# bf16 one-hot and transpose in the attention edge phase; deeper software pipeline and a Pool-side scale in the fusion phase

A Trainium2 kernel in raw Bass, reviewed for correctness before it was run.

## The reference

~~~python
import numpy as np
import jax
import jax.numpy as jnp
def _softmax(x, axis=-1):
    return jax.nn.softmax(x, axis=axis)
def _gelu(x):
    return jax.nn.gelu(x, approximate=True)
def _silu(x):
    return jax.nn.silu(x)
def _sigmoid(x):
    return jax.nn.sigmoid(x)
def _layernorm(x, axis=-1, eps=1e-05):
    m = jnp.mean(x, axis=axis, keepdims=True)
    v = jnp.var(x, axis=axis, keepdims=True)
    return (x - m) / jnp.sqrt(v + eps)
def _scatter_add(tgt, idx, src, axis=0):
    return tgt.at[idx].add(src)
def _segment_sum(src, seg, n):
    return jax.ops.segment_sum(src, seg, n)
kernel_name = 'mk_gnn_preln_d2_gnn_r8_438256'
def setup_inputs(seed: int=0):
    np.random.seed(seed)
    _w = jnp.asarray
    def _rec_inputs():
        import jax
        import jax.numpy as jnp
        _gk = jax.random.key(seed)
        x = -8.776e-05 + 1 * jax.random.normal(jax.random.fold_in(_gk, 1), (6250, 512), jnp.float32)
        _s = jax.random.randint(jax.random.fold_in(_gk, 2), (50000,), 0, 6250, jnp.int32)
        _d = jax.random.randint(jax.random.fold_in(_gk, 3), (50000,), 0, 6250, jnp.int32)
        _loop = jnp.arange(6250, dtype=jnp.int32)
        src = jnp.concatenate([_s, _d, _loop])
        dst = jnp.concatenate([_d, _s, _loop])
        _o = jnp.argsort(dst, stable=True)
        src = src[_o]
        dst = dst[_o]
        edge_type_4 = jax.random.randint(jax.random.fold_in(_gk, 12), (106250,), 0, 4, jnp.int32)
        return (x, src, dst, edge_type_4)
    x, src, dst, edge_type_4 = _rec_inputs()
    def _L0_gnn_setup():
        import jax, jax.numpy as jnp
        import numpy as np
        N = 1250
        E = 20000
        DIM = 512
        R = 4
        EPS = 1e-05
        def layer_norm(h, w, b):
            mu = jnp.mean(h, axis=-1, keepdims=True)
            var = jnp.mean((h - mu) ** 2, axis=-1, keepdims=True)
            return (h - mu) * jax.lax.rsqrt(var + EPS) * w + b
        key = jax.random.key(seed)
        ks = jax.random.split(key, 12)
        s = 0.02
        inp = {'x': jax.random.normal(ks[0], (N, DIM), dtype=jnp.float32), 'edge_index': jax.random.randint(ks[1], (2, E), 0, N, dtype=jnp.int64), 'edge_type': jax.random.randint(ks[2], (E,), 0, R, dtype=jnp.int64), 'self_W': jax.random.normal(ks[3], (DIM, DIM), dtype=jnp.float32) * s, 'self_b': jnp.zeros((DIM,), dtype=jnp.float32), 'rel_W': jax.random.normal(ks[4], (R, DIM, DIM), dtype=jnp.float32) * s, 'rel_b': jnp.zeros((R, DIM), dtype=jnp.float32), 'ln1_w': jnp.ones((DIM,), dtype=jnp.float32), 'ln1_b': jnp.zeros((DIM,), dtype=jnp.float32), 'W1': jax.random.normal(ks[5], (DIM, 2 * DIM), dtype=jnp.float32) * s, 'b1': jnp.zeros((2 * DIM,), dtype=jnp.float32), 'W2': jax.random.normal(ks[6], (2 * DIM, DIM), dtype=jnp.float32) * s, 'b2': jnp.zeros((DIM,), dtype=jnp.float32), 'ln2_w': jnp.ones((DIM,), dtype=jnp.float32), 'ln2_b': jnp.zeros((DIM,), dtype=jnp.float32)}
        return inp
    _L0_gnn_all = _L0_gnn_setup()
    _L0_gnn_in = {k: v for k, v in _L0_gnn_all.items() if k in ('self_W', 'self_b', 'rel_W', 'rel_b', 'ln1_w', 'ln1_b', 'W1', 'b1', 'W2', 'b2', 'ln2_w', 'ln2_b')}
    del _L0_gnn_all
    def _L1_gnn_setup():
        import jax, jax.numpy as jnp
        import numpy as np
        N_NODES = 6250
        N_EDGES = 100000
        IN_DIM = 512
        HIDDEN = 512
        HEADS = 4
        C_HEAD = HIDDEN // (2 * HEADS)
        NEG_SLOPE = 0.2
        BN_EPS = 1e-05
        def gat_conv(x, src, dst, W, att_src, att_dst, bias):
            N = x.shape[0]
            h = jnp.einsum('nd,dhc->nhc', x, W)
            a_s = jnp.sum(h * att_src, axis=-1)
            a_d = jnp.sum(h * att_dst, axis=-1)
            e = jax.nn.leaky_relu(a_s[src] + a_d[dst], NEG_SLOPE)
            m = jax.ops.segment_max(e, dst, num_segments=N)
            m = jnp.where(jnp.isfinite(m), m, 0.0)
            ex = jnp.exp(e - m[dst])
            denom = jax.ops.segment_sum(ex, dst, num_segments=N)
            alpha = ex / (denom[dst] + 1e-16)
            out = jax.ops.segment_sum(alpha[:, :, None] * h[src], dst, num_segments=N)
            return out.reshape(N, HEADS * C_HEAD) + bias
        key = jax.random.key(seed)
        ks = jax.random.split(key, 12)
        glorot = lambda k, shape, fan: jax.random.normal(k, shape, jnp.float32) * np.sqrt(2.0 / fan)
        inp = {'x': jax.random.normal(ks[0], (N_NODES, IN_DIM), jnp.float32), 'edge_index': jax.random.randint(ks[1], (2, N_EDGES), 0, N_NODES, dtype=jnp.int32).astype(jnp.int64), 'W_f': glorot(ks[2], (IN_DIM, HEADS, C_HEAD), IN_DIM), 'att_src_f': glorot(ks[3], (HEADS, C_HEAD), C_HEAD), 'att_dst_f': glorot(ks[4], (HEADS, C_HEAD), C_HEAD), 'bias_f': jnp.zeros((HEADS * C_HEAD,), jnp.float32), 'W_b': glorot(ks[5], (IN_DIM, HEADS, C_HEAD), IN_DIM), 'att_src_b': glorot(ks[6], (HEADS, C_HEAD), C_HEAD), 'att_dst_b': glorot(ks[7], (HEADS, C_HEAD), C_HEAD), 'bias_b': jnp.zeros((HEADS * C_HEAD,), jnp.float32), 'W_fuse': glorot(ks[8], (HIDDEN, HIDDEN), HIDDEN), 'b_fuse': jnp.zeros((HIDDEN,), jnp.float32), 'bn_gamma': jnp.ones((HIDDEN,), jnp.float32), 'bn_beta': jnp.zeros((HIDDEN,), jnp.float32)}
        return inp
    _L1_gnn_all = _L1_gnn_setup()
    _L1_gnn_in = {k: v for k, v in _L1_gnn_all.items() if k in ('W_f', 'att_src_f', 'att_dst_f', 'bias_f', 'W_b', 'att_src_b', 'att_dst_b', 'bias_b', 'W_fuse', 'b_fuse', 'bn_gamma', 'bn_beta')}
    del _L1_gnn_all
    return {'x': x, 'src': src, 'dst': dst, 'edge_type_4': edge_type_4, 'L0_gnn_self_W': _L0_gnn_in['self_W'], 'L0_gnn_self_b': _L0_gnn_in['self_b'], 'L0_gnn_rel_W': _L0_gnn_in['rel_W'], 'L0_gnn_rel_b': _L0_gnn_in['rel_b'], 'L0_gnn_ln1_w': _L0_gnn_in['ln1_w'], 'L0_gnn_ln1_b': _L0_gnn_in['ln1_b'], 'L0_gnn_W1': _L0_gnn_in['W1'], 'L0_gnn_b1': _L0_gnn_in['b1'], 'L0_gnn_W2': _L0_gnn_in['W2'], 'L0_gnn_b2': _L0_gnn_in['b2'], 'L0_gnn_ln2_w': _L0_gnn_in['ln2_w'], 'L0_gnn_ln2_b': _L0_gnn_in['ln2_b'], 'L1_gnn_W_f': _L1_gnn_in['W_f'], 'L1_gnn_att_src_f': _L1_gnn_in['att_src_f'], 'L1_gnn_att_dst_f': _L1_gnn_in['att_dst_f'], 'L1_gnn_bias_f': _L1_gnn_in['bias_f'], 'L1_gnn_W_b': _L1_gnn_in['W_b'], 'L1_gnn_att_src_b': _L1_gnn_in['att_src_b'], 'L1_gnn_att_dst_b': _L1_gnn_in['att_dst_b'], 'L1_gnn_bias_b': _L1_gnn_in['bias_b'], 'L1_gnn_W_fuse': _L1_gnn_in['W_fuse'], 'L1_gnn_b_fuse': _L1_gnn_in['b_fuse'], 'L1_gnn_bn_gamma': _L1_gnn_in['bn_gamma'], 'L1_gnn_bn_beta': _L1_gnn_in['bn_beta']}
def reference(x, src, dst, edge_type_4, L0_gnn_self_W, L0_gnn_self_b, L0_gnn_rel_W, L0_gnn_rel_b, L0_gnn_ln1_w, L0_gnn_ln1_b, L0_gnn_W1, L0_gnn_b1, L0_gnn_W2, L0_gnn_b2, L0_gnn_ln2_w, L0_gnn_ln2_b, L1_gnn_W_f, L1_gnn_att_src_f, L1_gnn_att_dst_f, L1_gnn_bias_f, L1_gnn_W_b, L1_gnn_att_src_b, L1_gnn_att_dst_b, L1_gnn_bias_b, L1_gnn_W_fuse, L1_gnn_b_fuse, L1_gnn_bn_gamma, L1_gnn_bn_beta):
    import jax
    import jax.numpy as jnp
    def _L0_gnn_ref(x, edge_index, edge_type, self_W, self_b, rel_W, rel_b, ln1_w, ln1_b, W1, b1, W2, b2, ln2_w, ln2_b):
        import jax, jax.numpy as jnp
        import numpy as np
        N = 1250
        E = 20000
        DIM = 512
        R = 4
        EPS = 1e-05
        def layer_norm(h, w, b):
            mu = jnp.mean(h, axis=-1, keepdims=True)
            var = jnp.mean((h - mu) ** 2, axis=-1, keepdims=True)
            return (h - mu) * jax.lax.rsqrt(var + EPS) * w + b
        n = x.shape[0]
        src, dst = (edge_index[0], edge_index[1])
        h_all = jnp.einsum('nd,rdf->nrf', x, rel_W) + rel_b
        msg = h_all[src, edge_type]
        agg = jax.ops.segment_sum(msg, dst, num_segments=n)
        deg = jax.ops.segment_sum(jnp.ones_like(dst, dtype=x.dtype), dst, num_segments=n)
        agg = agg / jnp.maximum(deg, 1.0)[:, None]
        h = x @ self_W + self_b + agg
        x1 = layer_norm(x + h, ln1_w, ln1_b)
        f = jax.nn.gelu(x1 @ W1 + b1, approximate=False) @ W2 + b2
        out = layer_norm(x1 + f, ln2_w, ln2_b)
        return out
    def _L1_gnn_ref(x, edge_index, W_f, att_src_f, att_dst_f, bias_f, W_b, att_src_b, att_dst_b, bias_b, W_fuse, b_fuse, bn_gamma, bn_beta):
        import jax, jax.numpy as jnp
        import numpy as np
        N_NODES = 6250
        N_EDGES = 100000
        IN_DIM = 512
        HIDDEN = 512
        HEADS = 4
        C_HEAD = HIDDEN // (2 * HEADS)
        NEG_SLOPE = 0.2
        BN_EPS = 1e-05
        def gat_conv(x, src, dst, W, att_src, att_dst, bias):
            N = x.shape[0]
            h = jnp.einsum('nd,dhc->nhc', x, W)
            a_s = jnp.sum(h * att_src, axis=-1)
            a_d = jnp.sum(h * att_dst, axis=-1)
            e = jax.nn.leaky_relu(a_s[src] + a_d[dst], NEG_SLOPE)
            m = jax.ops.segment_max(e, dst, num_segments=N)
            m = jnp.where(jnp.isfinite(m), m, 0.0)
            ex = jnp.exp(e - m[dst])
            denom = jax.ops.segment_sum(ex, dst, num_segments=N)
            alpha = ex / (denom[dst] + 1e-16)
            out = jax.ops.segment_sum(alpha[:, :, None] * h[src], dst, num_segments=N)
            return out.reshape(N, HEADS * C_HEAD) + bias
        src, dst = (edge_index[0], edge_index[1])
        fwd = gat_conv(x, src, dst, W_f, att_src_f, att_dst_f, bias_f)
        bwd = gat_conv(x, dst, src, W_b, att_src_b, att_dst_b, bias_b)
        combined = jnp.concatenate([fwd, bwd], axis=1)
        fused = combined @ W_fuse + b_fuse
        mean = jnp.mean(fused, axis=0)
        var = jnp.mean(jnp.square(fused - mean), axis=0)
        normed = (fused - mean) * jax.lax.rsqrt(var + BN_EPS) * bn_gamma + bn_beta
        return jax.nn.relu(normed)
    edge_index = jnp.stack([src, dst])
    h = jnp.maximum(_layernorm(x, axis=-1), 0.0)
    x = x + _L0_gnn_ref(h, edge_index, edge_type_4, L0_gnn_self_W, L0_gnn_self_b, L0_gnn_rel_W, L0_gnn_rel_b, L0_gnn_ln1_w, L0_gnn_ln1_b, L0_gnn_W1, L0_gnn_b1, L0_gnn_W2, L0_gnn_b2, L0_gnn_ln2_w, L0_gnn_ln2_b)
    h = jnp.maximum(_layernorm(x, axis=-1), 0.0)
    x = x + _L1_gnn_ref(h, edge_index, L1_gnn_W_f, L1_gnn_att_src_f, L1_gnn_att_dst_f, L1_gnn_bias_f, L1_gnn_W_b, L1_gnn_att_src_b, L1_gnn_att_dst_b, L1_gnn_bias_b, L1_gnn_W_fuse, L1_gnn_b_fuse, L1_gnn_bn_gamma, L1_gnn_bn_beta)
    return x
_drawn_inputs = setup_inputs
def setup_inputs(seed=0):
    import zlib
    import numpy as np
    out = dict(_drawn_inputs(seed))
    spreads = {'L0_gnn_self_b': (0.0, 0.1),
     'L0_gnn_rel_b': (0.0, 0.1),
     'L0_gnn_ln1_w': (1.0, 0.2),
     'L0_gnn_ln1_b': (0.0, 0.1),
     'L0_gnn_b1': (0.0, 0.404),
     'L0_gnn_b2': (0.0, 0.1),
     'L0_gnn_ln2_w': (1.0, 0.2),
     'L0_gnn_ln2_b': (0.0, 0.1),
     'L1_gnn_bias_f': (0.0, 0.8),
     'L1_gnn_bias_b': (0.0, 0.8),
     'L1_gnn_b_fuse': (0.0, 0.8),
     'L1_gnn_bn_gamma': (1.0, 0.2),
     'L1_gnn_bn_beta': (0.0, 0.1)}
    factors = {}
    for name, (base, spread) in spreads.items():
        noise = np.random.default_rng([zlib.crc32(name.encode()), seed]).standard_normal(out[name].shape)
        drawn = base * np.exp(spread * noise) if base else spread * noise
        out[name] = jnp.asarray(drawn.astype(out[name].dtype))
    for name, factor in factors.items():
        out[name] = (out[name] * factor).astype(out[name].dtype)
    return out
~~~

## The kernel before

This version passed the check below.

Parts that the change does not touch are left out, as marked.

~~~python
from contextlib import ExitStack
import concourse.bass as bass
from concourse import mybir
ALU = mybir.AluOpType
ACT = mybir.ActivationFunctionType
F32 = mybir.dt.float32
BF16 = mybir.dt.bfloat16
I32 = mybir.dt.int32
AX = mybir.AxisListType
P = 128
N = 6250
E = 106250
D = 512
R = 4
KD = D // P
FF = 2 * D
KF = FF // P
H = 4
C = D // (2 * H)
NB = (N + P - 1) // P
NPAD = NB * P
LAST = N - (NB - 1) * P
EC = 832
SG = 2
SE = SG * P
NG = (E + NB * (SE - 1)) // SE
NTILE = NG * SG
SLOTS = NTILE * P
HW = C + 1
TW = H * HW
PARTS = 3
TAIL = H + PARTS * H // 2
ROW = TW + TAIL
LN_EPS = 1e-5
BN_EPS = 1e-5
SLOPE = 0.2
TYPE_BITS = 2
LOCAL_BITS = 7
NODE_MASK = 0x1FFF
PAD_FLAG = 1 << 23
EMPTY = PAD_FLAG | (NPAD - 1) << (TYPE_BITS + LOCAL_BITS)
# ... lines 42 to 55 left out
def program(nc, a):
    x, out = a["x"], a["out"]
    with ExitStack() as whole:
        def dram(name, shape, dt=F32):
            return nc.dram_tensor(name, shape, dt, kind=a["scratch_kind"]).ap()
# ... lines 61 to 66 left out
        def sems(ctx, text):
            got = []
            for n in text.split():
                assert n not in names, n
                names.add(n)
                got.append(ctx.enter_context(nc.semaphore(n)))
            return got
        def sb(ctx, name, shape, dt=F32):
            return ctx.enter_context(nc.sbuf_tensor(name, shape, dt))
        def ps(ctx, name, shape, dt=F32):
            return ctx.enter_context(nc.psum_tensor(name, shape, dt))
# ... lines 78 to 98 left out
def scatter_records(nc, pool, d, send, slot_recs, stage, s_stage, s_sent):
    K = 8
# ... lines 101 to 115 left out
def sort_and_project(nc, a, g):
# ... lines 117 to 120 left out
    with ExitStack() as ctx:
# ... lines 122 to 167 left out
        NCONST = 11 + PARTS
        PER = 4
        block = ctx.enter_context(nc.Block())
        @block.gpsimd
        def _(pool):
            G = nc.gpsimd
# ... lines 174 to 220 left out
        def _(dve):
            V = nc.vector
# ... lines 223 to 287 left out
            def step(k, u, r):
# ... lines 289 to 292 left out
                for i in range(R + 1):
# ... lines 294 to 297 left out
                    if i == 0 and live(k, NB):
                        dve.wait_ge(s_x[u], r * 16 + 16)
                        V.bn_stats(stats[:, u], xin[:, u]).then_inc(s_stats, 1)
                        dve.wait_ge(s_stats, k + 1)
# ... lines 302 to 308 left out
                        V.scalar_tensor_tensor(shift[:, u:u + 1], mv[:, u, 0:1], -1.0, rstd[:, u:u + 1],
                                               ALU.mult, ALU.mult).then_inc(s_shift, 1)
                    if i == 1 and live(k, NB):
                        place(k, (2 + PER) * NB)
# ... lines 313 to 315 left out
        def _(act):
            act.wait_ge(s_counts, 1)
            def step(k, u, r):
                if live(k, NB):
# ... lines 320 to 327 left out
                    if reused(k, 2):
                        act.wait_ge(s_o, (k - 1) * (R + 1))
                    nc.scalar.copy(hT[:, u], p_t[:]).then_inc(s_hT, 1)
                if live(k - 2, NB):
                    q, v = k - 2, u
# ... lines 333 to 339 left out
        def _(pe):
            T = nc.tensor
            for d in range(2):
                pe.wait_ge(s_counts, d + 1)
                T.matmul(p_small[:, 0:NB], lower[:], counts[:], start=True, stop=True)
                T.matmul(p_small[:, 64:64 + NB], ones[:], counts[:], start=True, stop=True).then_inc(s_prefix, 1)
            pe.wait_ge(s_w, 16 * (R + 3))
            pe.wait_ge(s_self, KD)
            def step(k, u, r):
                if live(k, NB):
# ... lines 350 to 379 left out
def relational_edges(nc, a, g):
# ... lines 381 to 383 left out
    RING, RP = 4, 2
    W1 = D + 1
    with ExitStack() as ctx:
# ... lines 387 to 402 left out
        def _(act):
            act.wait_ge(s_unpacked, 1)
            def step(k, u, r):
                if reused(k, RING):
                    act.wait_ge(s_rows[u], r * (16 * SG))
                nc.scalar.copy(stage[:, u], rel_idx[:, bass.ds(k * SG, SG)]).then_inc(s_stage, 1)
            run_steps(act, NG, RING, 0, step)
        @block.gpsimd
        def _(pool):
            def step(k, u, r):
                pool.wait_ge(s_stage, k + 1)
                pool.nop(nofuse=True)
                if reused(k, RING):
                    pool.wait_ge(s_sum, k - (RING - 1))
                    pool.nop(nofuse=True)
                for j in range(SG):
# ... lines 419 to 423 left out
        def _(dve):
            V = nc.vector
            chain = [0]
            def link(ins):
                chain[0] += 1
                ins.then_inc(s_chain, 1)
                dve.wait_ge(s_chain, chain[0])
            dve.wait_ge(s_recs, 16)
            unpack(V, link, recs[:], scratch, rel_idx[:], True, local[:])
            V.memset(acc[:, 0:NB * W1], 0.0).then_inc(s_add, 1)
            V.memset(scratch[:], 0).then_inc(s_unpacked, 1)
            def step(k, u, r):
                if live(k, NG):
                    if reused(k, RP):
                        dve.wait_ge(s_sum, k - 1)
                    for j in range(SG):
                        V.tensor_scalar(hot[:, u % RP, j], iota_row[:], local[:, bass.ds(k * SG + j, 1)], None,
                                        ALU.is_equal).then_inc(s_hot, 1)
                if live(k - 1, NG):
                    b = dve.value_load(group_block[0:1, 0, bass.ds(k - 1, 1)], min_val=0, max_val=NB - 1)
                    dve.wait_ge(s_sum, k)
                    dve.wait_ge(s_add, k)
                    at = acc[:, bass.ds(b * W1, W1)]
# ... lines 447 to 449 left out
        def _(pe):
            T = nc.tensor
            def step(k, u, r):
                v = u % RP
                pe.wait_ge(s_hot, k * SG + SG)
                if reused(k, RP):
                    pe.wait_ge(s_add, k)
                pe.wait_ge(s_rows[u], r * (16 * SG) + 16 * SG)
                for j in range(SG):
                    T.matmul(p_sum[:, v, 0:D], hot[:, v, j], rows[u][j][:], start=(j == 0), stop=(j == SG - 1))
                    m = T.matmul(p_sum[:, v, D:W1], hot[:, v, j], ones[:, 0:1], start=(j == 0), stop=(j == SG - 1))
                m.then_inc(s_sum, 1)
            run_steps(pe, NG, RING, 0, step)
def relational_nodes(nc, a, g):
# ... lines 464 to 467 left out
    RING = 4
    with ExitStack() as ctx:
# ... lines 470 to 506 left out
        NA, NBB = 7, 11
# ... lines 508 to 530 left out
        def _(dve):
            V = nc.vector
            chain = [0]
            def link(ins):
                chain[0] += 1
                ins.then_inc(s_chain, 1)
                dve.wait_ge(s_chain, chain[0])
            for u in range(2):
                for d in range(2):
                    V.memset(table[:, u, d, :], 1.0).then_inc(s_set, 1)
            dve.wait_ge(s_w, 16 * 14)
            for c in range(KD):
# ... lines 543 to 560 left out
            def step(k, u, r):
                if live(k, NB):
# ... lines 563 to 570 left out
                    own_a(V.tensor_scalar(y[:, u], y[:, u], rstd[:, 0:1], shift[:, 0:1], ALU.mult, ALU.add), k, 7)
                    V.tensor_tensor(y[:, u], y[:, u], rows["ln1_w"][:], ALU.mult).then_inc(s_y, 1)
                    dve.wait_ge(s_y, 2 * k + 1)
                    V.tensor_tensor(y[:, u], y[:, u], rows["ln1_b"][:], ALU.add).then_inc(s_y, 1)
                if live(k - 2, NB):
                    q, w, v = k - 2, (u - 2) % RING, u % 2
                    dve.wait_ge(s_f, q + 1)
                    if reused(q, 2):
                        dve.wait_ge(s_mid[v], 8 * (q - v))
# ... lines 580 to 591 left out
                if live(k - 3, NB):
# ... lines 593 to 595 left out
                    for i, to in enumerate((g["aS"], g["aD"])):
                        V.tensor_copy(to[:, :, bass.ds(q, 1), :],
                                      p_a[:, i * 2 * H:(i + 1) * 2 * H].rearrange("p (d o h) -> p d o h", d=2, o=1)).then_inc(s_score, 1)
            run_steps(dve, NB, RING, 3, step)
        @block.scalar
        def _(act):
            S = nc.scalar
            act.wait_ge(s_w, 16 * 14)
            act.wait_ge(s_set, 4)
            def step(k, u, r):
                if live(k, NB):
# ... lines 607 to 622 left out
                if live(k - 2, NB):
# ... lines 624 to 629 left out
                    if reused(q, 1):
                        act.wait_ge(s_t3, q)
                    S.activation(n3[:], z[:, v], ACT.Relu, scale=rstd[:, 2:3], bias=shift[:, 2:3]).then_inc(s_n3, 1)
                if live(k - 1, NB):
                    q, v = k - 1, (u - 1) % 2
                    for m in range(KF):
                        act.wait_ge(s_u, q * KF + (m // 4 * 4 + 4))
                        if reused(q, 2) and m == 0:
                            act.wait_ge(s_f, q - 1)
                        S.activation(hid[:, v, m * P:(m + 1) * P], p_u[:, m // 4, (m % 4) * P:(m % 4 + 1) * P],
                                     ACT.Gelu, bias=b1[:, m:m + 1]).then_inc(s_hid, 1)
                if live(k - 2, NB):
                    q = k - 2
                    act.wait_ge(s_t3, q + 1)
                    if reused(q, 1):
                        act.wait_ge(s_g, q)
                    S.copy(n3T[:], p_t3[:]).then_inc(s_n3T, 1)
                if live(k, NB):
                    act.wait_ge(s_t1, k + 1)
                    if reused(k, 2):
                        act.wait_ge(s_u, (k - 1) * KF)
                    S.copy(yT[:, u % 2], p_t1[:]).then_inc(s_yT, 1)
            run_steps(act, NB, RING, 3, step)
            for u in range(2):
# ... lines 654 to 657 left out
        def _(pe):
            T = nc.tensor
            pe.wait_ge(s_w, 16 * 14)
            pe.wait_ge(s_wa, 1)
            def step(k, u, r):
# ... lines 663 to 680 left out
                if live(k, NB):
                    pe.wait_ge(s_y, 2 * k + 2)
                    if reused(k, 1):
                        pe.wait_ge(s_yT, k)
# ... lines 685 to 687 left out
                if live(k - 1, NB):
# ... lines 689 to 691 left out
                    for m in range(KF):
                        pe.wait_ge(s_hid, q * KF + (m + 1))
                        i = T.matmul(p_f[:, v], hid[:, v, m * P:(m + 1) * P], w2[:, m], start=(m == 0), stop=(m == KF - 1))
                    i.then_inc(s_f, 1)
                if live(k - 2, NB):
                    q, v = k - 2, u % 2
                    pe.wait_ge(s_n3T, q + 1)
                    if reused(q, 1):
                        pe.wait_ge(s_tabled, 2 * q)
                        pe.wait_ge(s_score, 2 * q)
                    for c in range(KD):
                        T.matmul(p_g[:], n3T[:, c * P:(c + 1) * P], wg[:, c], start=(c == 0), stop=(c == KD - 1))
# ... lines 704 to 708 left out
def gat_scores(nc, a, g):
    aS, aD = g["aS"], g["aD"]
    sb, ps, sems = g["sb"], g["ps"], g["sems"]
    with ExitStack() as ctx:
# ... lines 713 to 730 left out
        def _(pool):
            pool.wait_ge(s_least, 1)
            nc.gpsimd.partition_all_reduce(top[:], least[:], P, bass.bass_isa.ReduceOp.max).then_inc(s_top, 1)
        @block.vector
        def _(dve):
            V = nc.vector
            chain = [0]
            def link(ins):
                chain[0] += 1
                ins.then_inc(s_chain, 1)
                dve.wait_ge(s_chain, chain[0])
            link(V.tensor_reduce(least[:].rearrange("p (d h) -> p d h", d=2), aS[:].rearrange("p d b h -> p d h b"), AX.X, ALU.min))
            V.tensor_scalar(least[:], least[:], -1.0, None, ALU.mult).then_inc(s_least, 1)
            dve.wait_ge(s_recs, 32)
            for d in range(2):
# ... lines 746 to 756 left out
                for i in range(PARTS):
                    link(V.tensor_copy(parts[:, :, i * H:(i + 1) * H], rest[:]))
                    if i < PARTS - 1:
                        link(V.tensor_tensor(rest[:], rest[:], parts[:, :, i * H:(i + 1) * H], ALU.subtract))
            V.memset(scratch[:], 0).then_inc(s_scores, 1)
def gat_edges(nc, a, g):
    acc = g["acc"]
    local = g["local"][:].rearrange("p d t -> p (d t)")
    idx = g["node_idx"][:].rearrange("p d t -> p (d t)")
    group_block = g["group_block"][:].rearrange("p d k -> p (d k)")
    target_score = g["aD"][:].rearrange("p d b h -> p (d b h)")
    groups = 2 * NG
    ident, ident_bf, iota_row, pick = g["ident"], g["ident_bf"], g["iota_row"], g["pick"]
    sb, ps, sems = g["sb"], g["ps"], g["sems"]
    RING, R3, R2 = 6, 3, 2
    GE = SG * P
    SH = PARTS * H
    t = "E"
    with ExitStack() as ctx:
        stage = sb(ctx, "stage" + t, [P, RING, SG], I32)
        rows = [sb(ctx, f"rows{t}{i}", [P, SG, ROW]) for i in range(RING)]
        hot = sb(ctx, "hot" + t, [P, RING, SG, P])
        hotT = sb(ctx, "hotT" + t, [P, R3, GE])
        score = sb(ctx, "score" + t, [SH, R2, GE], BF16)
        masked = sb(ctx, "masked" + t, [P, H, GE], BF16)
        highest = sb(ctx, "highest" + t, [P, 2 * NB * H])
        fresh = sb(ctx, "fresh" + t, [P, H])
        total = sb(ctx, "total" + t, [P, H])
        node = sb(ctx, "node" + t, [P, R2, 2 * H])
        drop = sb(ctx, "drop" + t, [P, R2, H])
        factor = sb(ctx, "factor" + t, [P, RING, H])
        e = sb(ctx, "e" + t, [P, SG, H])
        weight = sb(ctx, "weight" + t, [P, R2, SG, H])
        msg = sb(ctx, "msg" + t, [P, R2, SG, TW])
        p_T = ps(ctx, "p_T" + t, [P, 512])
        p_x = ps(ctx, "p_x" + t, [P, R2, H, GE])
        p_n = ps(ctx, "p_n" + t, [P, 512])
        p_s = ps(ctx, "p_s" + t, [P, R2, 512])
        p_score = p_T[0:SH, GE:GE + GE // 2].bitcast(BF16)
        (s_set, s_stage, s_hot, s_T, s_score, s_hotT, s_x, s_fresh, s_node, s_max, s_drop, s_factor, s_n, s_e,
         s_weight, s_msg, s_msg_act, s_sum, s_scale, s_add, s_cand, s_total, s_e1, s_e2) = sems(
            ctx, " ".join(t.lower() + n for n in (
                "_set _stage _hot _T _score _hotT _x _fresh _node _max _drop _factor _n _e _weight _msg _msg_act _sum "
                "_scale _add _cand _total _e1 _e2").split()))
        s_rows = sems(ctx, " ".join(f"{t.lower()}_rows{i}" for i in range(RING)))
        block = ctx.enter_context(nc.Block())
        @block.gpsimd
        def _(pool):
            M = SG - 1
            LATE = RING - 1
            def step(k, u, r):
                if live(k, groups):
                    pool.wait_ge(s_stage, k + 1)
                    pool.nop(nofuse=True)
                    if reused(k, RING):
# ... lines 812 to 819 left out
                if live(k - LATE, groups):
                    q, v, v2 = k - LATE, (u - LATE) % RING, (u - LATE) % R2
                    if reused(q, R2):
                        pool.wait_ge(s_sum, q - 1)
                        pool.nop(nofuse=True)
                    pool.wait_ge(s_weight, q + 1)
                    pool.nop(nofuse=True)
                    nc.gpsimd.tensor_tensor(msg[:, v2, 0:M].rearrange("p j (h c) -> p j h c", h=H),
                                            rows[v][:, 0:M, 0:TW].rearrange("p j (h c) -> p j h c", h=H),
                                            weight[:, v2, 0:M].unsqueeze(3).broadcast_to([P, M, H, HW]), ALU.mult).then_inc(s_msg, 1)
            run_steps(pool, groups, RING, LATE, step)
        @block.scalar
        def _(act):
            S = nc.scalar
            AHEAD = 2
            def step(k, u, r):
                if live(k, groups):
                    if reused(k, RING):
                        act.wait_ge(s_rows[u], r * (16 * SG))
                    S.copy(stage[:, u], idx[:, bass.ds(k * SG, SG)]).then_inc(s_stage, 1)
                if live(k - AHEAD - 5, groups):
                    f, uf = k - AHEAD - 5, (u - AHEAD - 5) % RING
                    bf = act.value_load(group_block[0:1, bass.ds(f, 1)], min_val=0, max_val=2 * NB - 1)
                    at = acc[:, bass.ds(bf * TW, TW)].rearrange("p (h c) -> p h c", h=H)
                    act.wait_ge(s_factor, f + 1)
                    act.wait_ge(s_add, f + 1)
                    act.nop(nofuse=True)
                    for h in range(H):
                        i = S.activation(at[:, h], at[:, h], ACT.Copy, scale=factor[:, uf, h:h + 1])
                    i.then_inc(s_scale, 1)
                if live(k - AHEAD, groups):
                    q, v = k - AHEAD, (u - AHEAD) % RING
                    act.wait_ge(s_T, q + 1)
                    if reused(q, R2):
                        act.wait_ge(s_x, q - 1)
                    S.copy(score[:, v % R2], p_score).then_inc(s_score, 1)
                    if reused(q, R3):
                        act.wait_ge(s_n, q - 2)
                        act.wait_ge(s_fresh, (q - 2) * H)
                    S.copy(hotT[:, v % R3], p_T[:, 0:GE]).then_inc(s_hotT, 1)
                if live(k - AHEAD - 3, groups):
                    q, v = k - AHEAD - 3, (u - AHEAD - 3) % RING
                    act.wait_ge(s_e, q + 1)
                    if reused(q, R2):
                        act.wait_ge(s_msg, q - 1)
                    S.activation(weight[:, v % R2], e[:], ACT.Exp).then_inc(s_weight, 1)
                if live(k - AHEAD - 2, groups):
                    q, v = k - AHEAD - 2, (u - AHEAD - 2) % RING
                    act.wait_ge(s_drop, q + 1)
                    S.activation(factor[:, v], drop[:, v % R2], ACT.Exp).then_inc(s_factor, 1)
                if live(k - AHEAD - 3, groups):
                    q, v = k - AHEAD - 3, (u - AHEAD - 3) % RING
                    act.wait_ge(s_weight, q + 1)
                    if reused(q, R2):
                        act.wait_ge(s_sum, q - 1)
                    act.nop(nofuse=True)
                    for h in range(H):
# ... lines 877 to 881 left out
        def _(dve):
            V = nc.vector
            V.memset(acc[:, 0:2 * NB * TW], 0.0).then_inc(s_add, 1)
            V.scalar_tensor_tensor(highest[:], target_score, SLOPE,
                                   target_score, ALU.mult, ALU.max).then_inc(s_node, 1)
            per_edge = p_n[:, 0:SG * 2 * H].rearrange("p (j c) -> p j c", j=SG)
            def block_of(q):
                return dve.value_load(group_block[0:1, bass.ds(q, 1)], min_val=0, max_val=2 * NB - 1)
            blocks = [None] * RING
            def step(k, u, r):
                at_c, at_e, at_f = live(k - 2, groups), live(k - 3, groups), live(k - 5, groups)
                c, c2 = k - 2, u % R2
                x, w = k - 3, (u - 3) % RING
                f, f2 = k - 5, (u - 5) % R2
                if live(k, groups):
                    if reused(k, RING):
                        dve.wait_ge(s_sum, k - (RING - 1))
                    V.tensor_tensor(hot[:, u], iota_row[:].unsqueeze(1).broadcast_to([P, SG, P]),
                                    local[:, bass.ds(k * SG, SG)].unsqueeze(2).broadcast_to([P, SG, P]),
                                    ALU.is_equal).then_inc(s_hot, 1)
                if at_c:
                    dve.wait_ge(s_x, c + 1)
                    dve.wait_ge(s_hotT, c + 1)
                    if reused(c, 1):
                        dve.wait_ge(s_fresh, c * H)
                        dve.wait_ge(s_total, c)
                    dve.nop(nofuse=True)
                    for h in range(H):
                        V.tensor_tensor_reduce(masked[:, h], p_x[:, c2, h], hotT[:, (u - 2) % R3], 1.0, 0.0,
                                               ALU.mult, ALU.max, fresh[:, h:h + 1]).then_inc(s_fresh, 1)
                    blocks[u] = block_of(c)
                    bh = bass.ds(blocks[u] * H, H)
# ... lines 914 to 916 left out
                if at_e:
                    dve.wait_ge(s_n, x + 1)
                    if reused(x, 1):
                        dve.wait_ge(s_weight, x)
                    V.tensor_tensor(e[:], rows[w][:, :, TW:TW + H], per_edge[:, :, 0:H], ALU.add).then_inc(s_e1, 1)
                if at_c:
                    dve.wait_ge(s_fresh, c * H + H)
                    if reused(c, 1):
                        dve.wait_ge(s_max, c)
                    V.tensor_tensor(total[:], fresh[:], target, ALU.add).then_inc(s_total, 1)
                if at_e:
                    dve.wait_ge(s_e1, x + 1)
                    V.scalar_tensor_tensor(e[:], e[:], SLOPE, e[:], ALU.mult, ALU.max).then_inc(s_e2, 1)
                if at_c:
                    dve.wait_ge(s_total, c + 1)
                    V.scalar_tensor_tensor(total[:], total[:], SLOPE, total[:], ALU.mult, ALU.max).then_inc(s_cand, 1)
                if at_e:
                    dve.wait_ge(s_e2, x + 1)
                    V.tensor_tensor(e[:], e[:], per_edge[:, :, H:], ALU.subtract).then_inc(s_e, 1)
                if at_c:
                    if reused(c, R2):
                        dve.wait_ge(s_n, c - 1)
                    dve.wait_ge(s_node, c + 1)
                    dve.wait_ge(s_cand, c + 1)
                    dve.nop(nofuse=True)
                    V.tensor_tensor(node[:, c2, H:], total[:], highest[:, bh], ALU.max)
                    V.tensor_copy(node[:, c2, 0:H], target).then_inc(s_max, 1)
                if at_f:
                    dve.wait_ge(s_scale, f + 1)
                    dve.wait_ge(s_sum, f + 1)
                    dve.nop(nofuse=True)
                    V.tensor_tensor(acc[:, bass.ds(bf * TW, TW)], acc[:, bass.ds(bf * TW, TW)], p_s[:, f2, 0:TW],
                                    ALU.add).then_inc(s_add, 1)
                if at_c:
                    if reused(c, R2):
                        dve.wait_ge(s_factor, c - 1)
                    dve.wait_ge(s_max, c + 1)
                    V.tensor_tensor(drop[:, c2], highest[:, bh], node[:, c2, H:], ALU.subtract).then_inc(s_drop, 1)
                if at_c:
                    dve.wait_ge(s_drop, c + 1)
                    dve.nop(nofuse=True)
                    V.tensor_copy(highest[:, bh], node[:, c2, H:]).then_inc(s_node, 1)
            run_steps(dve, groups, RING, 5, step)
        @block.tensor
        def _(pe):
            T = nc.tensor
            def step(k, u, r):
                if live(k, groups):
                    pe.wait_ge(s_hot, k + 1)
                    if reused(k, 1):
                        pe.wait_ge(s_hotT, k)
                    for j in range(SG):
                        T.transpose(p_T[:, j * P:(j + 1) * P], hot[:, u, j], ident[:])
                    pe.wait_ge(s_rows[u], r * (16 * SG) + 16 * SG)
                    for j in range(SG):
                        i = T.transpose(p_score[:, j * P:(j + 1) * P], rows[u][:, j, TW + H:ROW].bitcast(BF16), ident_bf[:])
                    i.then_inc(s_T, 1)
                if live(k - 1, groups):
                    q, v = k - 1, (u - 1) % R2
                    pe.wait_ge(s_score, q + 1)
                    if reused(q, R2):
                        pe.wait_ge(s_fresh, (q - 1) * H)
                    for h in range(H):
                        i = T.matmul(p_x[:, v, h], pick[:, h], score[:, v], start=True, stop=True)
                    i.then_inc(s_x, 1)
                if live(k - 4, groups):
                    q, v, w = k - 4, (u - 4) % R2, (u - 4) % RING
                    pe.wait_ge(s_msg, q + 1)
                    pe.wait_ge(s_msg_act, q + 1)
                    if reused(q, R2):
                        pe.wait_ge(s_add, q)
                    for j in range(SG):
                        i = T.matmul(p_s[:, v, 0:TW], hot[:, w, j], msg[:, v, j], start=(j == 0), stop=(j == SG - 1))
                    i.then_inc(s_sum, 1)
                if live(k - 2, groups):
                    q, v = k - 2, u % R2
                    pe.wait_ge(s_max, q + 1)
                    if reused(q, 1):
                        pe.wait_ge(s_e, q)
                    for j in range(SG):
                        i = T.matmul(p_n[:, j * 2 * H:(j + 1) * 2 * H], hotT[:, (u - 2) % R3, j * P:(j + 1) * P], node[:, v],
                                     start=True, stop=True)
                    i.then_inc(s_n, 1)
            run_steps(pe, groups, RING, 4, step)
def fuse(nc, a, g):
    acc, ident, ones, ones_last, eps_col = g["acc"], g["ident"], g["ones"], g["ones_last"], g["eps_col"]
    sb, ps, sems = g["sb"], g["ps"], g["sems"]
    HC = H * C
    sides = acc[:, 0:2 * NB * TW].rearrange("p (d w) -> p d w", d=2)
    with ExitStack() as ctx:
# ... lines 1007 to 1009 left out
        inv = sb(ctx, "invF", [P, 2, H])
        comb = sb(ctx, "combF", [P, 2, 2, HC])
        combT = sb(ctx, "combTF", [P, 2, D])
        mean = sb(ctx, "meanF", [P, 2, HC])
        scale = sb(ctx, "scaleF", [P, 2, HC])
        square = sb(ctx, "squareF", [P, 2, D])
        mid = sb(ctx, "midF", [P, 2, D])
        y = sb(ctx, "yF", [P, 2, 2, HC])
        p_t = ps(ctx, "p_tF", [P, 2, 512])
        p_f = ps(ctx, "p_fF", [P, 2, 512])
        p_sum = ps(ctx, "p_sumF", [P, 2, 512])
        (s_w, s_own, s_comb, s_t, s_combT, s_f, s_fused, s_summed, s_mean, s_diff, s_square, s_squared, s_sd,
         s_chain, s_scale, s_own3, s_y) = sems(
            ctx, "f_w f_own f_comb f_t f_combT f_f f_fused f_summed f_mean f_diff f_square f_squared f_sd "
                 "f_chain f_scale f_own3 f_y")
        s_mid, s_out = sems(ctx, "f_mid0 f_mid1"), sems(ctx, "f_out0 f_out1")
        block = ctx.enter_context(nc.Block())
        def fused(k):
            return sides[:, :, bass.ds(k * TW, HC)]
        @block.sync
        def _(sp):
            sp.dma_start(wf[:], a["L1_gnn_W_fuse"].rearrange("(k p) f -> p k f", p=P)).then_inc(s_w, 16)
            for n, ap in rows.items():
                sp.dma_start(ap[:], a["L1_gnn_" + n].partition_broadcast(P)).then_inc(s_w, 16)
            for d, t in enumerate("fb"):
                sp.dma_start(bias[:, d], a["L1_gnn_bias_" + t].partition_broadcast(P)).then_inc(s_w, 16)
            def step(k, u, r):
                if reused(k, 2):
                    sp.wait_ge(s_y, k - 1)
                sp.dma_start(mid[:, u], x_rows(g["mid_rows"], k)).then_inc(s_mid[u], 16)
            run_steps(sp, NB, 2, 0, step)
        @block.vector
        def _(dve):
            V = nc.vector
            chain = [0]
            def link(ins):
                chain[0] += 1
                ins.then_inc(s_chain, 1)
                dve.wait_ge(s_chain, chain[0])
            NOWN = 3
            def own(ins, k, n):
# ... lines 1051 to 1053 left out
            def combine(k, u, r):
                if live(k, NB):
                    heads = sides[:, :, bass.ds(k * TW, TW)].rearrange("p d (h c) -> p d h c", h=H)
                    own(V.tensor_scalar(inv[:], heads[:, :, :, C], 1e-16, None, ALU.add), k, 1)
                    own(V.reciprocal(inv[:], inv[:]), k, 2)
                    if reused(k, 2):
                        dve.wait_ge(s_t, k - 1)
                    for d in range(2):
                        i = V.tensor_tensor(comb[:, u, d].rearrange("p (h c) -> p h c", h=H), heads[:, d, :, 0:C],
                                            inv[:, d].unsqueeze(2).broadcast_to([P, H, C]), ALU.mult)
                    own(i, k, 3)
                    V.tensor_tensor(comb[:, u], comb[:, u], bias[:], ALU.add).then_inc(s_comb, 1)
                if live(k - 1, NB):
                    q, v = k - 1, 1 - u
                    dve.wait_ge(s_f, k)
                    V.tensor_tensor(fused(q), p_f[:, v].rearrange("p (d c) -> p d c", d=2),
                                    rows["b_fuse"][:].rearrange("p (d c) -> p d c", d=2), ALU.add).then_inc(s_fused, 1)
            run_steps(dve, NB, 2, 1, combine)
            dve.wait_ge(s_summed, NB)
            link(V.tensor_scalar(mean[:], p_sum[:, 0].rearrange("p (d c) -> p d c", d=2), 1.0 / N, None, ALU.mult))
            def centre(k, u, r):
                V.tensor_tensor(fused(k), fused(k), mean[:], ALU.subtract).then_inc(s_diff, 1)
            run_steps(dve, NB, 2, 0, centre)
            dve.wait_ge(s_sd, 1)
            link(V.reciprocal(scale[:], scale[:]))
            link(V.tensor_tensor(scale[:], scale[:], rows["bn_gamma"][:].rearrange("p (d c) -> p d c", d=2), ALU.mult))
            def finish(k, u, r):
                if reused(k, 2):
                    dve.wait_ge(s_out[u], r * 16)
                V.tensor_tensor(y[:, u], fused(k), scale[:], ALU.mult).then_inc(s_own3, 1)
                dve.wait_ge(s_own3, 2 * k + 1)
                V.tensor_tensor(y[:, u], y[:, u], rows["bn_beta"][:].rearrange("p (d c) -> p d c", d=2),
                                ALU.add).then_inc(s_own3, 1)
                dve.wait_ge(s_own3, 2 * k + 2)
                dve.wait_ge(s_mid[u], r * 16 + 16)
                V.scalar_tensor_tensor(y[:, u], y[:, u], 0.0, mid[:, u].rearrange("p (d c) -> p d c", d=2),
                                       ALU.max, ALU.add).then_inc(s_y, 1)
            run_steps(dve, NB, 2, 0, finish)
        @block.scalar
        def _(act):
            S = nc.scalar
            def copy(k, u, r):
                act.wait_ge(s_t, k + 1)
                if reused(k, 2):
                    act.wait_ge(s_f, k - 1)
                S.copy(combT[:, u], p_t[:, u]).then_inc(s_combT, 1)
            run_steps(act, NB, 2, 0, copy)
            def squares(k, u, r):
                act.wait_ge(s_diff, k + 1)
                if reused(k, 2):
                    act.wait_ge(s_squared, k - 1)
                S.activation(square[:, u].rearrange("p (d c) -> p d c", d=2), fused(k), ACT.Square).then_inc(s_square, 1)
            run_steps(act, NB, 2, 0, squares)
            act.wait_ge(s_squared, NB)
            S.activation(scale[:], p_sum[:, 1].rearrange("p (d c) -> p d c", d=2), ACT.Sqrt, bias=eps_col[:],
                         scale=1.0 / N).then_inc(s_sd, 1)
            def store(k, u, r):
                act.wait_ge(s_y, k + 1)
                act.dma_start(x_rows(a["out"], k), y[:, u].rearrange("p d c -> p (d c)")).then_inc(s_out[u], 16)
            run_steps(act, NB, 2, 0, store)
            for u in range(2):
                act.wait_ge(s_out[u], 16 * len(range(u, NB, 2)))
        @block.tensor
        def _(pe):
            T = nc.tensor
            pe.wait_ge(s_w, 16 * 6)
            def last(k):
                return isinstance(k, int) and k == NB - 1
            def first(k):
                return isinstance(k, int) and k == 0
            def step(k, u, r):
                if live(k, NB):
                    pe.wait_ge(s_comb, k + 1)
                    if reused(k, 2):
                        pe.wait_ge(s_combT, k - 1)
                    for c in range(KD):
                        t = T.transpose(p_t[:, u, c * P:(c + 1) * P], comb[:, u].rearrange("p d c -> p (d c)")[:, c * P:(c + 1) * P],
                                        ident[:])
                    t.then_inc(s_t, 1)
                    pe.wait_ge(s_combT, k + 1)
                    if reused(k, 2):
                        pe.wait_ge(s_fused, k - 1)
                    for c in range(KD):
                        m = T.matmul(p_f[:, u], combT[:, u, c * P:(c + 1) * P], wf[:, c], start=(c == 0), stop=(c == KD - 1))
                    m.then_inc(s_f, 1)
                if live(k - 1, NB):
                    q = k - 1
                    pe.wait_ge(s_fused, k)
                    m = T.matmul(p_sum[:, 0], (ones_last if last(q) else ones)[:], fused(q), start=first(q), stop=last(q))
                    m.then_inc(s_summed, 1)
            run_steps(pe, NB, 2, 1, step)
            def var(k, u, r):
                pe.wait_ge(s_square, k + 1)
                T.matmul(p_sum[:, 1], (ones_last if last(k) else ones)[:], square[:, u],
                         start=first(k), stop=last(k)).then_inc(s_squared, 1)
            run_steps(pe, NB, 2, 0, var)
WEIGHTS = ["L0_gnn_self_W", "L0_gnn_self_b", "L0_gnn_rel_W", "L0_gnn_rel_b", "L0_gnn_ln1_w", "L0_gnn_ln1_b",
           "L0_gnn_W1", "L0_gnn_b1", "L0_gnn_W2", "L0_gnn_b2", "L0_gnn_ln2_w", "L0_gnn_ln2_b", "L1_gnn_W_f",
           "L1_gnn_att_src_f", "L1_gnn_att_dst_f", "L1_gnn_bias_f", "L1_gnn_W_b", "L1_gnn_att_src_b",
           "L1_gnn_att_dst_b", "L1_gnn_bias_b", "L1_gnn_W_fuse", "L1_gnn_b_fuse", "L1_gnn_bn_gamma", "L1_gnn_bn_beta"]
def kernel(**inputs):
    import numpy as _np
    import concourse.bacc as _bacc
# ... lines 1157 to 1169 left out
    for name, v in arrays.items():
        a[name] = nc.dram_tensor("in_" + name, v.shape, mybir.dt.from_np(v.dtype), kind="ExternalInput").ap()
    a["out"] = nc.dram_tensor("out_0", (NPAD, D), F32, kind="ExternalOutput").ap()
# ... lines 1173 to 1176 left out
~~~

## The change

In `gat_edges` the vector engine now builds the one-hot selector in bf16 in a three-deep ring `hot_bf`. The tensor engine transposes it with `ident_bf` into a bf16 view of `p_T`, and the scalar engine widens both the transpose and the one-hot itself into the fp32 buffers `hotT` and `hot`. In `fuse` the projection matmul is delayed by one step and the bias add and column sum by another, so the tensor engine does not wait for the copy or add it has just triggered. The final multiply by `scale` moves from the vector engine to the Pool engine, leaving only the beta add and the ReLU-plus-residual on the vector engine.

~~~diff
--- before.py
+++ after.py
@@ -765,17 +765,18 @@
     idx = g["node_idx"][:].rearrange("p d t -> p (d t)")
     group_block = g["group_block"][:].rearrange("p d k -> p (d k)")
     target_score = g["aD"][:].rearrange("p d b h -> p (d b h)")
     groups = 2 * NG
-    ident, ident_bf, iota_row, pick = g["ident"], g["ident_bf"], g["iota_row"], g["pick"]
+    ident_bf, iota_row, pick = g["ident_bf"], g["iota_row"], g["pick"]
     sb, ps, sems = g["sb"], g["ps"], g["sems"]
     RING, R3, R2 = 6, 3, 2
     GE = SG * P
     SH = PARTS * H
     t = "E"
     with ExitStack() as ctx:
         stage = sb(ctx, "stage" + t, [P, RING, SG], I32)
         rows = [sb(ctx, f"rows{t}{i}", [P, SG, ROW]) for i in range(RING)]
+        hot_bf = sb(ctx, "hot_bf" + t, [P, R3, SG, P], BF16)
         hot = sb(ctx, "hot" + t, [P, RING, SG, P])
         hotT = sb(ctx, "hotT" + t, [P, R3, GE])
         score = sb(ctx, "score" + t, [SH, R2, GE], BF16)
         masked = sb(ctx, "masked" + t, [P, H, GE], BF16)
@@ -791,13 +792,14 @@
         p_T = ps(ctx, "p_T" + t, [P, 512])
         p_x = ps(ctx, "p_x" + t, [P, R2, H, GE])
         p_n = ps(ctx, "p_n" + t, [P, 512])
         p_s = ps(ctx, "p_s" + t, [P, R2, 512])
+        p_hotT = p_T[:, 0:GE // 2].bitcast(BF16)
         p_score = p_T[0:SH, GE:GE + GE // 2].bitcast(BF16)
-        (s_set, s_stage, s_hot, s_T, s_score, s_hotT, s_x, s_fresh, s_node, s_max, s_drop, s_factor, s_n, s_e,
+        (s_stage, s_hot_bf, s_hot, s_T, s_score, s_hotT, s_x, s_fresh, s_node, s_max, s_drop, s_factor, s_n, s_e,
          s_weight, s_msg, s_msg_act, s_sum, s_scale, s_add, s_cand, s_total, s_e1, s_e2) = sems(
             ctx, " ".join(t.lower() + n for n in (
-                "_set _stage _hot _T _score _hotT _x _fresh _node _max _drop _factor _n _e _weight _msg _msg_act _sum "
+                "_stage _hot_bf _hot _T _score _hotT _x _fresh _node _max _drop _factor _n _e _weight _msg _msg_act _sum "
                 "_scale _add _cand _total _e1 _e2").split()))
         s_rows = sems(ctx, " ".join(f"{t.lower()}_rows{i}" for i in range(RING)))
         block = ctx.enter_context(nc.Block())
         @block.gpsimd
@@ -855,9 +857,12 @@
                     S.copy(score[:, v % R2], p_score).then_inc(s_score, 1)
                     if reused(q, R3):
                         act.wait_ge(s_n, q - 2)
                         act.wait_ge(s_fresh, (q - 2) * H)
-                    S.copy(hotT[:, v % R3], p_T[:, 0:GE]).then_inc(s_hotT, 1)
+                    S.copy(hotT[:, v % R3], p_hotT).then_inc(s_hotT, 1)
+                    if reused(q, RING):
+                        act.wait_ge(s_sum, q - (RING - 1))
+                    S.copy(hot[:, v], hot_bf[:, v % R3]).then_inc(s_hot, 1)
                 if live(k - AHEAD - 3, groups):
                     q, v = k - AHEAD - 3, (u - AHEAD - 3) % RING
                     act.wait_ge(s_e, q + 1)
                     if reused(q, R2):
@@ -893,13 +898,14 @@
                 c, c2 = k - 2, u % R2
                 x, w = k - 3, (u - 3) % RING
                 f, f2 = k - 5, (u - 5) % R2
                 if live(k, groups):
-                    if reused(k, RING):
-                        dve.wait_ge(s_sum, k - (RING - 1))
-                    V.tensor_tensor(hot[:, u], iota_row[:].unsqueeze(1).broadcast_to([P, SG, P]),
+                    if reused(k, R3):
+                        dve.wait_ge(s_hot, k - (R3 - 1))
+                        dve.wait_ge(s_T, k - (R3 - 1))
+                    V.tensor_tensor(hot_bf[:, u % R3], iota_row[:].unsqueeze(1).broadcast_to([P, SG, P]),
                                     local[:, bass.ds(k * SG, SG)].unsqueeze(2).broadcast_to([P, SG, P]),
-                                    ALU.is_equal).then_inc(s_hot, 1)
+                                    ALU.is_equal).then_inc(s_hot_bf, 1)
                 if at_c:
                     dve.wait_ge(s_x, c + 1)
                     dve.wait_ge(s_hotT, c + 1)
                     if reused(c, 1):
@@ -961,13 +967,13 @@
         def _(pe):
             T = nc.tensor
             def step(k, u, r):
                 if live(k, groups):
-                    pe.wait_ge(s_hot, k + 1)
+                    pe.wait_ge(s_hot_bf, k + 1)
                     if reused(k, 1):
                         pe.wait_ge(s_hotT, k)
                     for j in range(SG):
-                        T.transpose(p_T[:, j * P:(j + 1) * P], hot[:, u, j], ident[:])
+                        T.transpose(p_hotT[:, j * P:(j + 1) * P], hot_bf[:, u % R3, j], ident_bf[:])
                     pe.wait_ge(s_rows[u], r * (16 * SG) + 16 * SG)
                     for j in range(SG):
                         i = T.transpose(p_score[:, j * P:(j + 1) * P], rows[u][:, j, TW + H:ROW].bitcast(BF16), ident_bf[:])
                     i.then_inc(s_T, 1)
@@ -982,8 +988,9 @@
                 if live(k - 4, groups):
                     q, v, w = k - 4, (u - 4) % R2, (u - 4) % RING
                     pe.wait_ge(s_msg, q + 1)
                     pe.wait_ge(s_msg_act, q + 1)
+                    pe.wait_ge(s_hot, q + 1)
                     if reused(q, R2):
                         pe.wait_ge(s_add, q)
                     for j in range(SG):
                         i = T.matmul(p_s[:, v, 0:TW], hot[:, w, j], msg[:, v, j], start=(j == 0), stop=(j == SG - 1))
@@ -1018,11 +1025,11 @@
         p_t = ps(ctx, "p_tF", [P, 2, 512])
         p_f = ps(ctx, "p_fF", [P, 2, 512])
         p_sum = ps(ctx, "p_sumF", [P, 2, 512])
         (s_w, s_own, s_comb, s_t, s_combT, s_f, s_fused, s_summed, s_mean, s_diff, s_square, s_squared, s_sd,
-         s_chain, s_scale, s_own3, s_y) = sems(
+         s_chain, s_scale, s_scaled, s_own3, s_y) = sems(
             ctx, "f_w f_own f_comb f_t f_combT f_f f_fused f_summed f_mean f_diff f_square f_squared f_sd "
-                 "f_chain f_scale f_own3 f_y")
+                 "f_chain f_scale f_scaled f_own3 f_y")
         s_mid, s_out = sems(ctx, "f_mid0 f_mid1"), sems(ctx, "f_out0 f_out1")
         block = ctx.enter_context(nc.Block())
         def fused(k):
             return sides[:, :, bass.ds(k * TW, HC)]
@@ -1062,34 +1069,40 @@
                         i = V.tensor_tensor(comb[:, u, d].rearrange("p (h c) -> p h c", h=H), heads[:, d, :, 0:C],
                                             inv[:, d].unsqueeze(2).broadcast_to([P, H, C]), ALU.mult)
                     own(i, k, 3)
                     V.tensor_tensor(comb[:, u], comb[:, u], bias[:], ALU.add).then_inc(s_comb, 1)
-                if live(k - 1, NB):
-                    q, v = k - 1, 1 - u
-                    dve.wait_ge(s_f, k)
+                if live(k - 2, NB):
+                    q, v = k - 2, u
+                    dve.wait_ge(s_f, q + 1)
                     V.tensor_tensor(fused(q), p_f[:, v].rearrange("p (d c) -> p d c", d=2),
                                     rows["b_fuse"][:].rearrange("p (d c) -> p d c", d=2), ALU.add).then_inc(s_fused, 1)
-            run_steps(dve, NB, 2, 1, combine)
+            run_steps(dve, NB, 2, 2, combine)
             dve.wait_ge(s_summed, NB)
             link(V.tensor_scalar(mean[:], p_sum[:, 0].rearrange("p (d c) -> p d c", d=2), 1.0 / N, None, ALU.mult))
             def centre(k, u, r):
                 V.tensor_tensor(fused(k), fused(k), mean[:], ALU.subtract).then_inc(s_diff, 1)
             run_steps(dve, NB, 2, 0, centre)
             dve.wait_ge(s_sd, 1)
             link(V.reciprocal(scale[:], scale[:]))
-            link(V.tensor_tensor(scale[:], scale[:], rows["bn_gamma"][:].rearrange("p (d c) -> p d c", d=2), ALU.mult))
+            V.tensor_tensor(scale[:], scale[:], rows["bn_gamma"][:].rearrange("p (d c) -> p d c", d=2), ALU.mult).then_inc(s_scale, 1)
             def finish(k, u, r):
-                if reused(k, 2):
-                    dve.wait_ge(s_out[u], r * 16)
-                V.tensor_tensor(y[:, u], fused(k), scale[:], ALU.mult).then_inc(s_own3, 1)
-                dve.wait_ge(s_own3, 2 * k + 1)
+                dve.wait_ge(s_scaled, k + 1)
                 V.tensor_tensor(y[:, u], y[:, u], rows["bn_beta"][:].rearrange("p (d c) -> p d c", d=2),
                                 ALU.add).then_inc(s_own3, 1)
-                dve.wait_ge(s_own3, 2 * k + 2)
+                dve.wait_ge(s_own3, k + 1)
                 dve.wait_ge(s_mid[u], r * 16 + 16)
                 V.scalar_tensor_tensor(y[:, u], y[:, u], 0.0, mid[:, u].rearrange("p (d c) -> p d c", d=2),
                                        ALU.max, ALU.add).then_inc(s_y, 1)
             run_steps(dve, NB, 2, 0, finish)
+        @block.gpsimd
+        def _(pool):
+            pool.wait_ge(s_scale, 1)
+            def scaled(k, u, r):
+                if reused(k, 2):
+                    pool.wait_ge(s_out[u], r * 16)
+                    pool.nop(nofuse=True)
+                nc.gpsimd.tensor_tensor(y[:, u], fused(k), scale[:], ALU.mult).then_inc(s_scaled, 1)
+            run_steps(pool, NB, 2, 0, scaled)
         @block.scalar
         def _(act):
             S = nc.scalar
             def copy(k, u, r):
@@ -1129,20 +1142,22 @@
                     for c in range(KD):
                         t = T.transpose(p_t[:, u, c * P:(c + 1) * P], comb[:, u].rearrange("p d c -> p (d c)")[:, c * P:(c + 1) * P],
                                         ident[:])
                     t.then_inc(s_t, 1)
-                    pe.wait_ge(s_combT, k + 1)
-                    if reused(k, 2):
-                        pe.wait_ge(s_fused, k - 1)
+                if live(k - 1, NB):
+                    q, v = k - 1, 1 - u
+                    pe.wait_ge(s_combT, q + 1)
+                    if reused(q, 2):
+                        pe.wait_ge(s_fused, q - 1)
                     for c in range(KD):
-                        m = T.matmul(p_f[:, u], combT[:, u, c * P:(c + 1) * P], wf[:, c], start=(c == 0), stop=(c == KD - 1))
+                        m = T.matmul(p_f[:, v], combT[:, v, c * P:(c + 1) * P], wf[:, c], start=(c == 0), stop=(c == KD - 1))
                     m.then_inc(s_f, 1)
-                if live(k - 1, NB):
-                    q = k - 1
-                    pe.wait_ge(s_fused, k)
+                if live(k - 2, NB):
+                    q = k - 2
+                    pe.wait_ge(s_fused, q + 1)
                     m = T.matmul(p_sum[:, 0], (ones_last if last(q) else ones)[:], fused(q), start=first(q), stop=last(q))
                     m.then_inc(s_summed, 1)
-            run_steps(pe, NB, 2, 1, step)
+            run_steps(pe, NB, 2, 2, step)
             def var(k, u, r):
                 pe.wait_ge(s_square, k + 1)
                 T.matmul(p_sum[:, 1], (ones_last if last(k) else ones)[:], square[:, u],
                          start=first(k), stop=last(k)).then_inc(s_squared, 1)
~~~

## The check

The check is the build for the chip, then a run in the instruction-level simulator with its race detector on. The run must end, and the outputs must be finite and agree with the reference within bounds. The ways it can end:

A. it passes
B. a data race: two accesses to the same memory (SBUF, PSUM or DRAM) that nothing orders, a PSUM bank conflict among them
C. a semaphore race: a wait that different increments can meet, or an increment or clear that is not ordered with a wait and can change what the wait sees
D. deadlock or hang: instructions wait on each other for ever, whether the build finds the cycle, the simulator stops, or the run times out
E. NaN or inf turns up in an output or on the way
F. wrong values: finite, but they differ from the reference by more than the check allows
G. a read of memory that was never written or still holds another tile's data, or an access out of bounds
H. the build refuses the kernel: no space, an operand or instruction that the hardware rules do not allow, or a check of the builder such as low-precision accumulation
I. the chip stops the program with an error

## The review, before the run

**`hot_bf` (3 slots).** DVE writes slot k%3. PE transposes and the ACT widening copy read it.
- PE waits `s_hot_bf, k + 1`. ACT is ordered through `s_T, q + 1`, which PE posts after that wait.
- Before reuse, DVE waits for `s_hot` and `s_T` to reach `k - (R3 - 1)` = k-2. That is the count after group k-3, the slot's last user.
- RING is 6, so `u % R3` and `v % R3` agree with k%3 and q%3.

**`hot` (6 slots).** The writer is now ACT and the only visible reader is the `p_s` matmul.
- Read after write is covered by `pe.wait_ge(s_hot, q + 1)`.
- Write after read is covered by `act.wait_ge(s_sum, q - (RING - 1))`, meaning group q-6 has been summed.
- `s_hot` has one incrementing engine and reaches 926. The largest wait is 926.

**Cycle check in `gat_edges`.**
- DVE step k now needs ACT step k-1, the copy for group k-3.
- Before that copy, ACT step k-1 needs `s_T` from PE step k-3, `s_x` and `s_n` from PE step k-4, and `s_fresh` and `s_add` from DVE step k-4.
- DVE step k-4's accumulator add needs the scale at the head of ACT step k-2, before that step's factor wait on `s_drop`. Every edge goes back to earlier work, so there is no cycle.
- The removed DVE wait on `s_sum` guarded `hot`. The other visible buffers keep explicit waits.

**PSUM view.**
- `p_hotT` covers fp32 columns 0–127 as 256 bf16 columns. `p_score` still starts at column 256, so they do not overlap.
- The Trainium skill's "PSUM — Partial Sum Buffer" says 2-byte transposes land correctly for unit-step, even-length, 4-byte-aligned runs. Each run here is 128 elements starting at byte 0 or 256.
- Input, identity and output are all bf16. PE still waits `s_hotT, k` before overwriting the bank.
- Zeros and ones are exact in bf16, so `hot` and `hotT` hold the same values as before.

**Space.** `hot_bf` adds 3·2·128·2 = 1536 bytes per partition. The phase's visible buffers and `acc` come to roughly 160 KB.

**`fuse` pipeline.**
- PE step k transposes block k, projects k-1 into `p_f[:, v]` with `v = 1 - u`, and sums k-2.
- Projection q waits `s_combT, q + 1`, and `s_fused, q - 1` for the bank that q-2 used.
- DVE step k adds the bias for k-2 from `p_f[:, u]`, which has the right parity, after `s_f, q + 1`. That comes from the projection in PE step k-1, which needs bias adds only up to k-4.
- ACT overwrites `combT[:, u]` only after `s_f, k - 1`. DVE overwrites `comb[:, u]` after `s_t, k - 1`.
- With 49 blocks and late 2, the final bias add and sum are at step 50. `s_summed` reaches 49, as DVE expects.
- `fused(q)` overwrites block q two DVE steps after its heads were read.

**Pool scale.**
- `scale` is ready through `s_scale`. DVE posts it after `s_sd`, which follows every `s_diff` through ACT and PE, so all centred blocks are complete.
- `y[:, u]` is reused after `s_out[u], r * 16`, the store of k-2. That store itself followed `s_y`.
- DVE waits `s_scaled, k + 1`. `s_own3` now counts one per step and is awaited as k+1.
- All operands are in SBUF, fp32 and `[P, 2, 256]`. The Trainium skill's "GPSIMD Engine Reference" forbids Pool PSUM.
- Pool's `s_scale` wait has no `nop` after it, but instruction order carries it to later multiplies.

**Names.** `ident` and `s_set` have no visible remaining use in `gat_edges`. `f_scaled` is new and `f_scale` was already declared.

**Least trusted place.** `run_steps` is not shown. With ring 2 and late 2, `first(q)` needs step k=2 unrolled with an integer k. If the dynamic loop began at k=2, the first column-sum matmul would lose `start=True`. `var`, at late 0, shows that at least one ring is peeled. A loop in which `live` and `reused` always hold should peel late plus ring, which is 4 steps here.

A 0.81, B 0.05, C 0.02, D 0.03, E 0.01, F 0.05, G 0.01, H 0.02, I 0.00

Forecast: A

## The result

The version passed the check.

## Which parts matter

Each of these was run through the same check:

- the change without its part at lines 897 to 965 (from `if reused(k, RING):`) of the kernel before: produced NaN or inf ("NonfiniteError: p_TE has 23 nan elements, 0.0701904296875%")
- the change without its part at lines 1079 to 1144 (from `link(V.tensor_tensor(scale[:], scale[:], rows["bn_gamma"][:].rearrange`) of the kernel before: passed the check

## Why

**The bf16 ring.** `hot_bf` has one writer and two readers. PE transposes a slot after `pe.wait_ge(s_hot_bf, k + 1)`. ACT widens it after `act.wait_ge(s_T, q + 1)`, which follows that transpose. DVE refills the slot only after `dve.wait_ge(s_hot, k - (R3 - 1))`, that is k-2, the count once group k-3 has been widened. Group k-3 was the slot's last user.

A wait of `k - R3` would stop at group k-4. At k = 3 and k = 4 the nearest other wait, `dve.wait_ge(s_hotT, c + 1)` in step k-1, covers only the `hotT` copy, which stands just before the widening copy in ACT's code. The widening read could then meet DVE's write. From k = 5 on, DVE's waits on `s_weight` and `s_factor` in step k-1 are met by ACT instructions that follow that widening copy. This slip was not run.

**The change of writer for `hot`.** ACT refills a slot after `act.wait_ge(s_sum, q - (RING - 1))`, so group q-6 has been summed. PE reads it after `pe.wait_ge(s_hot, q + 1)`. ACT also posts `s_msg_act` for that group in a later step, so this PE wait may be redundant; no run removed it.

**What the first reduced run shows.** Lines 897 to 965 hold DVE's write to the bf16 ring and PE's first wait. Without them DVE still writes `hot`, while the transposes still read `hot_bf`, which nothing in the printed phase then writes. The run stopped with "p_TE has 23 nan elements, 0.0701904296875%". That percentage is 23 of 32,768, the size of the `p_hotT` view of 128 by 256. So the bf16 writer and reader must move together. That so few elements are NaN suggests leftover bytes in the slot, but the message does not settle this.

**The PSUM view.** `p_hotT` fills fp32 columns 0 to 127 and `p_score` starts at column 256. Values are 0 and 1, exact in bf16. PE waits `s_hotT, k` before writing the bank again, and the visible writes to it are all transposes, so no partial sum is open there.

**The fusion pipeline.** With two slots, block k-1 lies in `1 - u` and block k-2 in `u`. PE projects into `p_f[:, v]` with `q, v = k - 1, 1 - u`, and DVE reads with `q, v = k - 2, u` after `dve.wait_ge(s_f, q + 1)`. PE refills a bank after `pe.wait_ge(s_fused, q - 1)`. Keeping `1 - u` on the DVE side would read another block's projection (not run).

The second reduced run restores lines 1079 to 1144: PE's old order with `run_steps(pe, NB, 2, 1, step)`, and DVE's own scale. It passed with DVE already two steps late. PE's delay and the Pool multiply are therefore not needed for correctness: DVE's wait names a block's own count, whichever PE step produces it.

**The Pool scale.** DVE adds beta after `dve.wait_ge(s_scaled, k + 1)`, and Pool refills `y` after `pool.wait_ge(s_out[u], r * 16)`. DVE now raises `s_own3` once per block, matching `dve.wait_ge(s_own3, k + 1)`. Keeping the old `2 * k + 2` would ask for 2 at k = 0 when only 1 increment could have come: a hang (not run).

**First flag.** `first(q)` must see an integer 0 at step 2. `run_steps` is left out, so the support for this is the full version's pass. The reduced run used PE's late value of 1 and says nothing about it.

The evidence does not test any single wait alone.

## On a chip

The Trainium skill's "PSUM — Partial Sum Buffer" reports, as measured on trn2, that 2-byte transposes land correctly for unit-step runs of even length that start on a 4-byte boundary, which `p_hotT` keeps. No run on a chip is shown, so the timing of the Pool multiply beside the vector engine, and any gain from the change, stay open.

## The review in hindsight

The forecast was right. The deciding step was to follow each wait back to a group or block number: `k - (R3 - 1)` to group k-3, `s_sum` to group q-6, and the slot parities `1 - u` and `u` for the two lags in `fuse`. The cycle check also compared the order of the scale and the `s_drop` wait in ACT's code, an order on which the kernel before already depended through DVE's waits on `s_hotT` and `s_scale`.

Naming `first(q)` under `run_steps` as the least trusted place was fair, since that code is left out, and the pass answers it.

One figure cannot be recounted in full. The sizes listed in `gat_edges` plus the used part of `acc` come to about 135 KB per partition; the review's 160 KB would have to include the index, local and group tables that the phase also reads, whose allocations are left out. Nothing turned on the difference. The cycle check also left out ACT's new `s_sum` wait, which reaches back to PE step k-5 and closes no cycle.

## What to carry to other kernels

When a buffer gets a new writer or a narrower staging copy, move writer, reader and semaphore together: the reduced run that kept the bf16 reader without its writer ended in NaN. When stages are delayed by a step, recompute each slot parity and each count from the block number; the run with only the vector engine delayed passed because its wait named the block's own count. When an engine gives up one of two increments per step, rewrite every wait on that semaphore.
